# Prologue of a raw-Bass graph network kernel reordered around per-chunk input loads, with the engine loops unrolled in Python

A Trainium2 kernel in raw Bass, reviewed for correctness before it was run.

## The reference

~~~python
import numpy as np
import jax
import jax.numpy as jnp
def _softmax(x, axis=-1):
    return jax.nn.softmax(x, axis=axis)
def _gelu(x):
    return jax.nn.gelu(x, approximate=True)
def _silu(x):
    return jax.nn.silu(x)
def _sigmoid(x):
    return jax.nn.sigmoid(x)
def _layernorm(x, axis=-1, eps=1e-05):
    m = jnp.mean(x, axis=axis, keepdims=True)
    v = jnp.var(x, axis=axis, keepdims=True)
    return (x - m) / jnp.sqrt(v + eps)
def _scatter_add(tgt, idx, src, axis=0):
    return tgt.at[idx].add(src)
def _segment_sum(src, seg, n):
    return jax.ops.segment_sum(src, seg, n)
kernel_name = 'mk_adj_resnorm_d2_adj_r2_897307'
def setup_inputs(seed: int=0):
    np.random.seed(seed)
    _w = jnp.asarray
    def _rec_inputs():
        import jax
        import jax.numpy as jnp
        _gk = jax.random.key(seed)
        x = -0.000929 + 1 * jax.random.normal(jax.random.fold_in(_gk, 1), (4096, 128), jnp.float32)
        _a = jax.random.bernoulli(jax.random.fold_in(_gk, 2), 0.00195312, (4096, 4096))
        _a = jnp.logical_or(_a, jnp.eye(4096, dtype=bool))
        _af = _a.astype(jnp.float32)
        _af = _af * jax.random.uniform(jax.random.fold_in(_gk, 3), (4096, 4096), jnp.float32, 0.05, 1)
        adj = _af
        return (x, adj)
    x, adj = _rec_inputs()
    def _L0_gnn_setup():
        import jax, jax.numpy as jnp
        import numpy as np
        NEG_SLOPE = 0.01
        N_U, N_V = (4096, 4096)
        U_F, V_F = (128, 128)
        HIDS = [128, 128]
        NUM_ROUNDS = 3
        def _glorot(key, fan_in, fan_out):
            lim = np.sqrt(6.0 / (fan_in + fan_out)).astype(np.float32)
            return jax.random.uniform(key, (fan_in, fan_out), jnp.float32, -lim, lim)
        def _mlp(x, W1, b1, W2, b2, W3, b3):
            a = jax.nn.leaky_relu
            x = a(x @ W1 + b1, NEG_SLOPE)
            x = a(x @ W2 + b2, NEG_SLOPE)
            return a(x @ W3 + b3, NEG_SLOPE)
        key = jax.random.key(seed)
        ks = jax.random.split(key, 12)
        inp = {'u_node_feats': jax.random.normal(ks[0], (N_U, U_F), jnp.float32), 'v_node_feats': jax.random.normal(ks[1], (N_V, V_F), jnp.float32), 'uv_adj_mat': jax.random.uniform(ks[2], (N_V, N_U), jnp.float32), 'vu_adj_mat': jax.random.uniform(ks[3], (N_U, N_V), jnp.float32)}
        dims_uv = [U_F] + HIDS + [V_F]
        dims_vu = [V_F] + HIDS + [U_F]
        k = 4
        for tag, dims in (('uv', dims_uv), ('vu', dims_vu)):
            for i in range(3):
                inp[f'{tag}_W{i + 1}'] = _glorot(ks[k], dims[i], dims[i + 1])
                k += 1
                inp[f'{tag}_b{i + 1}'] = jnp.zeros((dims[i + 1],), jnp.float32)
        return inp
    _L0_gnn_all = _L0_gnn_setup()
    _L0_gnn_in = {k: v for k, v in _L0_gnn_all.items() if k in ('v_node_feats', 'uv_W1', 'uv_b1', 'uv_W2', 'uv_b2', 'uv_W3', 'uv_b3', 'vu_W1', 'vu_b1', 'vu_W2', 'vu_b2', 'vu_W3', 'vu_b3')}
    del _L0_gnn_all
    def _L1_gnn_setup():
        import jax, jax.numpy as jnp
        import numpy as np
        N = 5000
        IN_C = 128
        OUT_C = 128
        key = jax.random.key(seed)
        k1, k2, k3 = jax.random.split(key, 3)
        x = jax.random.normal(k1, (N, IN_C), dtype=jnp.float32)
        edge_index = jax.random.uniform(k2, (N, N), dtype=jnp.float32)
        limit = float(np.sqrt(6.0 / (IN_C + OUT_C)))
        weight = jax.random.uniform(k3, (IN_C, OUT_C), dtype=jnp.float32, minval=-limit, maxval=limit)
        return {'x': x, 'edge_index': edge_index, 'weight': weight}
    _L1_gnn_all = _L1_gnn_setup()
    _L1_gnn_in = {k: v for k, v in _L1_gnn_all.items() if k in ('weight',)}
    del _L1_gnn_all
    return {'x': x, 'adj': adj, 'L0_gnn_v_node_feats': _L0_gnn_in['v_node_feats'], 'L0_gnn_uv_W1': _L0_gnn_in['uv_W1'], 'L0_gnn_uv_b1': _L0_gnn_in['uv_b1'], 'L0_gnn_uv_W2': _L0_gnn_in['uv_W2'], 'L0_gnn_uv_b2': _L0_gnn_in['uv_b2'], 'L0_gnn_uv_W3': _L0_gnn_in['uv_W3'], 'L0_gnn_uv_b3': _L0_gnn_in['uv_b3'], 'L0_gnn_vu_W1': _L0_gnn_in['vu_W1'], 'L0_gnn_vu_b1': _L0_gnn_in['vu_b1'], 'L0_gnn_vu_W2': _L0_gnn_in['vu_W2'], 'L0_gnn_vu_b2': _L0_gnn_in['vu_b2'], 'L0_gnn_vu_W3': _L0_gnn_in['vu_W3'], 'L0_gnn_vu_b3': _L0_gnn_in['vu_b3'], 'L1_gnn_weight': _L1_gnn_in['weight']}
def reference(x, adj, L0_gnn_v_node_feats, L0_gnn_uv_W1, L0_gnn_uv_b1, L0_gnn_uv_W2, L0_gnn_uv_b2, L0_gnn_uv_W3, L0_gnn_uv_b3, L0_gnn_vu_W1, L0_gnn_vu_b1, L0_gnn_vu_W2, L0_gnn_vu_b2, L0_gnn_vu_W3, L0_gnn_vu_b3, L1_gnn_weight):
    import jax
    import jax.numpy as jnp
    def _L0_gnn_ref(u_node_feats, v_node_feats, uv_adj_mat, vu_adj_mat, uv_W1, uv_b1, uv_W2, uv_b2, uv_W3, uv_b3, vu_W1, vu_b1, vu_W2, vu_b2, vu_W3, vu_b3):
        import jax, jax.numpy as jnp
        import numpy as np
        NEG_SLOPE = 0.01
        N_U, N_V = (4096, 4096)
        U_F, V_F = (128, 128)
        HIDS = [128, 128]
        NUM_ROUNDS = 3
        def _glorot(key, fan_in, fan_out):
            lim = np.sqrt(6.0 / (fan_in + fan_out)).astype(np.float32)
            return jax.random.uniform(key, (fan_in, fan_out), jnp.float32, -lim, lim)
        def _mlp(x, W1, b1, W2, b2, W3, b3):
            a = jax.nn.leaky_relu
            x = a(x @ W1 + b1, NEG_SLOPE)
            x = a(x @ W2 + b2, NEG_SLOPE)
            return a(x @ W3 + b3, NEG_SLOPE)
        u, v = (u_node_feats, v_node_feats)
        for _ in range(NUM_ROUNDS):
            v = _mlp(uv_adj_mat @ u, uv_W1, uv_b1, uv_W2, uv_b2, uv_W3, uv_b3)
            u = _mlp(vu_adj_mat @ v, vu_W1, vu_b1, vu_W2, vu_b2, vu_W3, vu_b3)
        return v
    def _L1_gnn_ref(x, edge_index, weight):
        import jax, jax.numpy as jnp
        import numpy as np
        N = 5000
        IN_C = 128
        OUT_C = 128
        support = jnp.matmul(x, weight)
        output = jnp.matmul(edge_index, support)
        return output
    x = _layernorm(x + _L0_gnn_ref(x, L0_gnn_v_node_feats, adj, adj, L0_gnn_uv_W1, L0_gnn_uv_b1, L0_gnn_uv_W2, L0_gnn_uv_b2, L0_gnn_uv_W3, L0_gnn_uv_b3, L0_gnn_vu_W1, L0_gnn_vu_b1, L0_gnn_vu_W2, L0_gnn_vu_b2, L0_gnn_vu_W3, L0_gnn_vu_b3), axis=-1)
    x = _layernorm(x + _L1_gnn_ref(x, adj, L1_gnn_weight), axis=-1)
    return x
_drawn_inputs = setup_inputs
def setup_inputs(seed=0):
    import zlib
    import numpy as np
    out = dict(_drawn_inputs(seed))
    spreads = {'L0_gnn_uv_b1': (0.0, 0.1),
     'L0_gnn_uv_b2': (0.0, 0.1),
     'L0_gnn_uv_b3': (0.0, 0.1),
     'L0_gnn_vu_b1': (0.0, 0.1),
     'L0_gnn_vu_b2': (0.0, 0.1),
     'L0_gnn_vu_b3': (0.0, 0.1)}
    factors = {}
    for name, (base, spread) in spreads.items():
        noise = np.random.default_rng([zlib.crc32(name.encode()), seed]).standard_normal(out[name].shape)
        drawn = base * np.exp(spread * noise) if base else spread * noise
        out[name] = jnp.asarray(drawn.astype(out[name].dtype))
    for name, factor in factors.items():
        out[name] = (out[name] * factor).astype(out[name].dtype)
    return out
~~~

## The kernel before

This version passed the check below.

~~~python
from contextlib import ExitStack
import concourse.bass as bass
from concourse import mybir
F32 = mybir.dt.float32
F32R = mybir.dt.float32r
ALU = mybir.AluOpType
ACT = mybir.ActivationFunctionType
N = 4096
D = 128
CHUNK = 512
CHUNKS = N // CHUNK
BLOCKS = N // D
GROUPS = 8
PER_GROUP = BLOCKS // GROUPS
GROUP = PER_GROUP * CHUNK
SLOTS = 4
LEAD = SLOTS - 1
KEPT = 2
ROUND_TRIPS = 2
PRODUCTS = 2 * ROUND_TRIPS + 2
STEPS = PRODUCTS * CHUNKS
NORM_STEP = (PRODUCTS - 2) * CHUNKS
LAST_STEP = (PRODUCTS - 1) * CHUNKS
SLOPE = 0.01
EPS = 1e-5
WEIGHTS = ["uv_W1", "uv_W2", "uv_W3", "vu_W1", "vu_W2", "vu_W3", "gcn_W"]
BIASES = ["uv_b1", "uv_b2", "uv_b3", "vu_b1", "vu_b2", "vu_b3"]
LAYER_2_AT, LAYER_3_AT, PROJECT_AT = 1, 3, 5
NORM_LAYER_2_AT, NORM_LAYER_3_AT, NORM_CENTER_AT, NORM_VAR_AT, NORM_PROJECT_AT, NORM_SPREAD_AT = 1, 2, 4, 5, 6, 6
LAST_CENTER_AT, LAST_VAR_AT, LAST_SPREAD_AT = 1, 2, 5
def gnn_kernel(nc, adj, x_t, weights, biases, out_t):
    with ExitStack() as ctx:
        def sbuf(name, shape, dtype=F32):
            return ctx.enter_context(nc.sbuf_tensor(name, shape, dtype))
        def psum(name, shape):
            return ctx.enter_context(nc.psum_tensor(name, shape, F32))
        def sem(name):
            return ctx.enter_context(nc.semaphore(name))
        raw = [sbuf(f"raw{s}", [D, GROUP]) for s in range(SLOTS)]
        kept = [sbuf(f"kept{k}", [D, GROUP]) for k in range(KEPT)]
        high = [sbuf(f"high{s}", [D, GROUP], F32R) for s in range(SLOTS)]
        low = [sbuf(f"low{s}", [D, GROUP], F32R) for s in range(SLOTS)]
        p_high = [sbuf(f"p_high{i}", [D, N], F32R) for i in range(2)]
        p_low = [sbuf(f"p_low{i}", [D, N], F32R) for i in range(2)]
        resid = sbuf("resid", [D, N])
        w = {name: sbuf(f"w_{name}", [D, D]) for name in WEIGHTS}
        b = {name: sbuf(f"b_{name}", [D, 1]) for name in BIASES}
        average = sbuf("average", [D, 1])
        centering = sbuf("centering", [D, D])
        identity = sbuf("identity", [D, D])
        ones = sbuf("ones", [D, D])
        eps = sbuf("eps", [D, 1])
        z = sbuf("z", [D, CHUNK])
        h = sbuf("h", [D, CHUNK])
        centered = sbuf("centered", [D, CHUNK])
        squared = sbuf("squared", [D, CHUNK])
        repeated = squared
        std = sbuf("std", [D, CHUNK // D])
        rstd = sbuf("rstd", [D, CHUNK // D])
        normed = [z, sbuf("normed1", [D, CHUNK])]
        acc = [psum(f"acc{i}", [D, CHUNK]) for i in range(2)]
        layer = psum("layer", [D, CHUNK])
        proj = [psum(f"proj{i}", [D, CHUNK]) for i in range(2)]
        minus_mean = psum("minus_mean", [D, CHUNK])
        var = psum("var", [D, CHUNK])
        spread = psum("spread", [D, CHUNK])
        x_loaded = [sem("x_loaded_first"), sem("x_loaded_rest")]
        kept_loaded = [sem(f"kept_loaded{k}") for k in range(KEPT)]
        consts_loaded = sem("consts_loaded")
        consts_set = sem("consts_set")
        raw_loaded = [sem(f"raw_loaded{s}") for s in range(SLOTS)]
        high_ready = sem("high_ready")
        low_ready = sem("low_ready")
        group_used = sem("group_used")
        z_ready = sem("z_ready")
        h_ready = sem("h_ready")
        layer_done = sem("layer_done")
        proj_done = sem("proj_done")
        p_high_ready = sem("p_high_ready")
        p_low_ready = sem("p_low_ready")
        sum_ready = sem("sum_ready")
        center_done = sem("center_done")
        centered_ready = sem("centered_ready")
        squared_ready = sem("squared_ready")
        var_done = sem("var_done")
        std_ready = sem("std_ready")
        rstd_ready = sem("rstd_ready")
        repeated_ready = sem("repeated_ready")
        spread_done = sem("spread_done")
        normed_ready = sem("normed_ready")
        out_stored = [sem(f"out_stored{i}") for i in range(2)]
        last_stored = [sem(f"last_stored{i}") for i in range(2)]
        CONSTS_SET = 7
        N_CONSTS = 16 * (len(WEIGHTS) - 1 + len(BIASES))
        IN_CHUNK = CHUNK // D
        X_FIRST = 2 * CHUNK
        FIRST_SPLITS = 2
        def blocks_of(chunk):
            return bass.ds(chunk * CHUNK, CHUNK)
        def block_of(chunk, j):
            return bass.ds(chunk * CHUNK + j * D, D)
        def block_in(tile, j):
            return tile[:, j * D:(j + 1) * D]
        def loads_of(product, chunk, g):
            passes = g % SLOTS >= SLOTS - KEPT
            per_product = CHUNKS * GROUPS // SLOTS - (1 if passes else 0)
            passed = 1 if passes and not (isinstance(chunk, int) and chunk == 0 and g < GROUPS) else 0
            return product * per_product + (chunk * (GROUPS // SLOTS) + g // SLOTS + 1 - passed)
        def kept_of(chunk, g):
            return kept[g - GROUPS + KEPT] if (isinstance(chunk, int) and chunk == 0
                                               and GROUPS - KEPT <= g < GROUPS) else None
        def split_ahead(split, product, chunk, first, last):
            for g in range(first + LEAD, last + LEAD):
                split((product * CHUNKS + chunk) * GROUPS + g, g % SLOTS,
                      loads_of(product, chunk, g), kept_of(chunk, g))
        block = ctx.enter_context(nc.Block())
        @block.sync
        def _(sp):
            sp.dma_start(w["uv_W1"][:], weights["uv_W1"]).then_inc(x_loaded[0], 16)
            sp.dma_start(resid[:, 0:X_FIRST], x_t[:, 0:X_FIRST]).then_inc(x_loaded[0], 16)
            def load(group, chunk, g):
                if not isinstance(group, int) or group >= SLOTS:
                    sp.wait_ge(low_ready, group - SLOTS + 1)
                sp.dma_start(raw[g % SLOTS][:], adj[chunk, g]).then_inc(raw_loaded[g % SLOTS], 16)
            sp.dma_start(resid[:, X_FIRST:], x_t[:, X_FIRST:]).then_inc(x_loaded[1], 16)
            for g in range(GROUPS - KEPT):
                load(g, 0, g)
            for k in range(KEPT):
                sp.dma_start(kept[k][:], adj[0, GROUPS - KEPT + k]).then_inc(kept_loaded[k], 16)
            with sp.Fori(1, CHUNKS) as c:
                for g in range(GROUPS):
                    load(c * GROUPS + g, bass.ds(c, 1), g)
            with sp.Fori(1, PRODUCTS) as product:
                for g in range(GROUPS - KEPT):
                    load(product * CHUNKS * GROUPS + g, 0, g)
                with sp.Fori(1, CHUNKS) as c:
                    for g in range(GROUPS):
                        load((product * CHUNKS + c) * GROUPS + g, bass.ds(c, 1), g)
            for c in (CHUNKS - 2, CHUNKS - 1):
                sp.wait_ge(normed_ready, CHUNKS + c + 1)
                sp.dma_start(out_t[c], normed[c % 2][:]).then_inc(last_stored[c % 2], 16)
            for i in range(2):
                sp.wait_ge(last_stored[i], 16)
        @block.gpsimd
        def _(pool):
            nc.gpsimd.memset(average[:], 1.0 / D).then_inc(consts_set, 1)
            nc.gpsimd.memset(eps[:], EPS).then_inc(consts_set, 1)
            nc.gpsimd.memset(ones[:], 1.0).then_inc(consts_set, 1)
            nc.gpsimd.memset(identity[:], 0.0).then_inc(consts_set, 1)
            nc.gpsimd.memset(centering[:], -1.0 / D).then_inc(consts_set, 1)
            pool.wait_ge(consts_set, 5)
            for matrix, diagonal_value in ((identity, 1.0), (centering, 1.0 - 1.0 / D)):
                nc.gpsimd.affine_select(out=matrix[:], in_=matrix[:], compare_op=ALU.not_equal,
                                        fill=diagonal_value, base=0, pattern=[[-1, D]],
                                        channel_multiplier=1).then_inc(consts_set, 1)
            for name in WEIGHTS[1:]:
                pool.dma_start(w[name][:], weights[name]).then_inc(consts_loaded, 16)
            for name in BIASES:
                pool.dma_start(b[name][:], biases[name]).then_inc(consts_loaded, 16)
            with pool.Fori(0, CHUNKS - 3, 2) as c:
                for i in range(2):
                    pool.wait_ge(normed_ready, CHUNKS + c + i + 1)
                    pool.dma_start(out_t[bass.ds(c + i, 1)], normed[i][:]).then_inc(out_stored[i], 16)
            for i in range(2):
                pool.wait_ge(out_stored[i], 16 * (CHUNKS // 2 - 1))
        @block.scalar
        def _(act):
            def split(group, slot, loads, kept_tile):
                if kept_tile is None:
                    act.wait_ge(raw_loaded[slot], loads * 16)
                elif isinstance(group, int):
                    act.wait_ge(kept_loaded[kept.index(kept_tile)], 16)
                if not isinstance(group, int) or group >= SLOTS:
                    act.wait_ge(group_used, group - SLOTS + 1)
                source = raw[slot] if kept_tile is None else kept_tile
                nc.scalar.activation(high[slot][:], source[:], ACT.Copy).then_inc(high_ready, 1)
            def project_high(step, chunk, side, parity):
                act.wait_ge(proj_done, CHUNKS + step + 1)
                nc.scalar.activation(p_high[parity][:, blocks_of(chunk)], proj[side][:],
                                     ACT.Copy).then_inc(p_high_ready, 1)
            def first_bias(step, side, way):
                act.wait_ge(group_used, (step + 1) * GROUPS)
                nc.scalar.activation(z[:], acc[side][:], ACT.Identity,
                                     bias=b[f"{way}_b1"][:]).then_inc(z_ready, 1)
            def later_bias(step, k, way):
                act.wait_ge(layer_done, step * 2 + k - 1)
                nc.scalar.activation(z[:], layer[:], ACT.Identity,
                                     bias=b[f"{way}_b{k}"][:]).then_inc(z_ready, 1)
            def squares(n):
                act.wait_ge(center_done, n + 1)
                nc.scalar.activation(squared[:], minus_mean[:], ACT.Square).then_inc(squared_ready, 1)
                nc.scalar.activation(centered[:], minus_mean[:], ACT.Copy).then_inc(centered_ready, 1)
            def deviation(n):
                act.wait_ge(var_done, n + 1)
                nc.scalar.activation(std[:], var[:, 0:IN_CHUNK], ACT.Sqrt, bias=eps[:]).then_inc(std_ready, 1)
            def repeat_deviation(n):
                act.wait_ge(rstd_ready, n + 1)
                for j in range(IN_CHUNK):
                    last = nc.scalar.activation(block_in(repeated, j), ones[:], ACT.Copy,
                                                scale=rstd[:, j:j + 1])
                last.then_inc(repeated_ready, 1)
            def project_norm_high(step, chunk, side):
                act.wait_ge(rstd_ready, step - NORM_STEP + 1)
                act.wait_ge(proj_done, CHUNKS + step + 1)
                for j in range(IN_CHUNK):
                    last = nc.scalar.activation(p_high[1][:, block_of(chunk, j)], block_in(proj[side], j),
                                                ACT.Copy, scale=rstd[:, j:j + 1])
                last.then_inc(p_high_ready, 1)
            def round_tail(step, running, chunk, side, way, parity):
                def ahead(first, last):
                    split_ahead(split, *running, first, last)
                first_bias(step, side, way)
                ahead(0, LAYER_2_AT + 1)
                later_bias(step, 2, way)
                ahead(LAYER_2_AT + 1, LAYER_3_AT + 1)
                later_bias(step, 3, way)
                ahead(LAYER_3_AT + 1, PROJECT_AT + 1)
                project_high(step, chunk, side, parity)
                ahead(PROJECT_AT + 1, GROUPS)
            def norm_tail(step, running, chunk, side):
                n = step - NORM_STEP
                def ahead(first, last):
                    split_ahead(split, *running, first, last)
                first_bias(step, side, "uv")
                ahead(0, NORM_LAYER_2_AT + 1)
                later_bias(step, 2, "uv")
                ahead(NORM_LAYER_2_AT + 1, NORM_LAYER_3_AT + 1)
                later_bias(step, 3, "uv")
                ahead(NORM_LAYER_3_AT + 1, NORM_CENTER_AT + 1)
                squares(n)
                ahead(NORM_CENTER_AT + 1, NORM_VAR_AT + 1)
                deviation(n)
                ahead(NORM_VAR_AT + 1, NORM_PROJECT_AT + 1)
                repeat_deviation(n)
                project_norm_high(step, chunk, side)
                ahead(NORM_PROJECT_AT + 1, GROUPS)
            def last_tail(step, chunk, side, splits):
                n = step - NORM_STEP
                def ahead(first, last):
                    split_ahead(split, PRODUCTS - 1, chunk + 1, first, min(last, splits))
                ahead(0, LAST_CENTER_AT + 1)
                squares(n)
                ahead(LAST_CENTER_AT + 1, LAST_VAR_AT + 1)
                deviation(n)
                ahead(LAST_VAR_AT + 1, LAST_SPREAD_AT)
                repeat_deviation(n)
                ahead(LAST_SPREAD_AT, GROUPS)
            for c in range(CHUNKS):
                project_high(c - CHUNKS, c, c % 2, 0)
                if c >= CHUNKS - 2 * FIRST_SPLITS and c % 2:
                    g = (c + 1 - CHUNKS) // 2 + FIRST_SPLITS - 1
                    split(g, g % SLOTS, loads_of(0, 0, g), kept_of(0, g))
            for g in range(FIRST_SPLITS, GROUPS + LEAD):
                split(g, g % SLOTS, loads_of(0, 0, g), kept_of(0, g))
            act.wait_ge(consts_loaded, N_CONSTS)
            act.wait_ge(consts_set, CONSTS_SET)
            with act.Fori(0, ROUND_TRIPS) as trip:
                for i, way in enumerate(("uv", "vu")):
                    product = trip * 2 + i
                    with act.Fori(0, CHUNKS - 3, 2) as c:
                        for side in range(2):
                            round_tail(product * CHUNKS + c + side, (product, c + side + 1), c + side,
                                       side, way, 1 - i)
                    round_tail(product * CHUNKS + CHUNKS - 2, (product, CHUNKS - 1), CHUNKS - 2, 0, way, 1 - i)
                    round_tail(product * CHUNKS + CHUNKS - 1, (product + 1, 0), CHUNKS - 1, 1, way, 1 - i)
            with act.Fori(0, CHUNKS - 3, 2) as c:
                for side in range(2):
                    norm_tail(NORM_STEP + c + side, (PRODUCTS - 2, c + side + 1), c + side, side)
            norm_tail(LAST_STEP - 2, (PRODUCTS - 2, CHUNKS - 1), CHUNKS - 2, 0)
            norm_tail(LAST_STEP - 1, (PRODUCTS - 1, 0), CHUNKS - 1, 1)
            with act.Fori(0, CHUNKS - 3, 2) as c:
                for side in range(2):
                    last_tail(LAST_STEP + c + side, c + side, side, GROUPS)
            last_tail(STEPS - 2, CHUNKS - 2, 0, GROUPS - LEAD)
            last_tail(STEPS - 1, CHUNKS - 1, 1, 0)
        @block.vector
        def _(dve):
            def split(group, slot, loads, kept_tile):
                dve.wait_ge(high_ready, group + 1)
                if not isinstance(group, int) or group >= SLOTS:
                    dve.wait_ge(group_used, group - SLOTS + 1)
                source = raw[slot] if kept_tile is None else kept_tile
                nc.vector.tensor_tensor(low[slot][:], source[:], high[slot][:].bitcast(F32),
                                        ALU.subtract).then_inc(low_ready, 1)
            def leaky(step, k):
                dve.wait_ge(z_ready, step * 3 + k)
                nc.vector.scalar_tensor_tensor(out=h[:], in0=z[:], scalar=SLOPE, in1=z[:],
                                               op0=ALU.mult, op1=ALU.max).then_inc(h_ready, 1)
            def project_low(step, chunk, side, parity):
                dve.wait_ge(p_high_ready, CHUNKS + step + 1)
                nc.vector.tensor_tensor(p_low[parity][:, blocks_of(chunk)], proj[side][:],
                                        p_high[parity][:, blocks_of(chunk)].bitcast(F32),
                                        ALU.subtract).then_inc(p_low_ready, 1)
            def add_resid(step, chunk):
                dve.wait_ge(h_ready, step * 3 + 3)
                nc.vector.tensor_tensor(h[:], h[:], resid[:, blocks_of(chunk)],
                                        ALU.add).then_inc(sum_ready, 1)
            def add_resid_last(step, chunk, side):
                dve.wait_ge(group_used, (step + 1) * GROUPS)
                nc.vector.tensor_tensor(h[:], acc[side][:], resid[:, blocks_of(chunk)],
                                        ALU.add).then_inc(sum_ready, 1)
            def invert(n):
                dve.wait_ge(std_ready, n + 1)
                nc.vector.reciprocal(rstd[:], std[:]).then_inc(rstd_ready, 1)
            def project_norm_low(step, chunk, side):
                dve.wait_ge(rstd_ready, step - NORM_STEP + 1)
                dve.wait_ge(p_high_ready, CHUNKS + step + 1)
                for j in range(IN_CHUNK):
                    last = nc.vector.scalar_tensor_tensor(
                        out=p_low[1][:, block_of(chunk, j)], in0=block_in(proj[side], j),
                        scalar=rstd[:, j:j + 1], in1=p_high[1][:, block_of(chunk, j)].bitcast(F32),
                        op0=ALU.mult, op1=ALU.subtract)
                last.then_inc(p_low_ready, 1)
            def norm(n, target):
                dve.wait_ge(spread_done, n + 1)
                dve.wait_ge(centered_ready, n + 1)
                nc.vector.tensor_tensor(target, centered[:], spread[:], ALU.mult).then_inc(normed_ready, 1)
            def round_tail(step, running, chunk, side, parity):
                def ahead(first, last):
                    split_ahead(split, *running, first, last)
                leaky(step, 1)
                ahead(0, LAYER_2_AT + 1)
                leaky(step, 2)
                ahead(LAYER_2_AT + 1, LAYER_3_AT + 1)
                leaky(step, 3)
                ahead(LAYER_3_AT + 1, PROJECT_AT + 1)
                project_low(step, chunk, side, parity)
                ahead(PROJECT_AT + 1, GROUPS)
            def norm_tail(step, running, chunk, side):
                n = step - NORM_STEP
                def ahead(first, last):
                    split_ahead(split, *running, first, last)
                leaky(step, 1)
                ahead(0, NORM_LAYER_2_AT + 1)
                leaky(step, 2)
                ahead(NORM_LAYER_2_AT + 1, NORM_LAYER_3_AT + 1)
                leaky(step, 3)
                add_resid(step, chunk)
                ahead(NORM_LAYER_3_AT + 1, NORM_VAR_AT + 1)
                invert(n)
                ahead(NORM_VAR_AT + 1, NORM_PROJECT_AT + 1)
                project_norm_low(step, chunk, side)
                ahead(NORM_PROJECT_AT + 1, NORM_SPREAD_AT + 1)
                norm(n, resid[:, blocks_of(chunk)])
                ahead(NORM_SPREAD_AT + 1, GROUPS)
            def last_tail(step, chunk, side, splits):
                n = step - NORM_STEP
                def ahead(first, last):
                    split_ahead(split, PRODUCTS - 1, chunk + 1, first, min(last, splits))
                add_resid_last(step, chunk, side)
                ahead(0, LAST_VAR_AT + 1)
                invert(n)
                ahead(LAST_VAR_AT + 1, LAST_SPREAD_AT + 1)
                if not isinstance(chunk, int) or chunk >= 2:
                    dve.wait_ge(out_stored[side], (chunk - side) * 8)
                norm(n, normed[side][:])
                ahead(LAST_SPREAD_AT + 1, GROUPS)
            for c in range(CHUNKS):
                project_low(c - CHUNKS, c, c % 2, 0)
                if c >= CHUNKS - 2 * FIRST_SPLITS and c % 2:
                    g = (c + 1 - CHUNKS) // 2 + FIRST_SPLITS - 1
                    split(g, g % SLOTS, loads_of(0, 0, g), kept_of(0, g))
            for g in range(FIRST_SPLITS, GROUPS + LEAD):
                split(g, g % SLOTS, loads_of(0, 0, g), kept_of(0, g))
            with dve.Fori(0, ROUND_TRIPS) as trip:
                for i in range(2):
                    product = trip * 2 + i
                    with dve.Fori(0, CHUNKS - 3, 2) as c:
                        for side in range(2):
                            round_tail(product * CHUNKS + c + side, (product, c + side + 1), c + side,
                                       side, 1 - i)
                    round_tail(product * CHUNKS + CHUNKS - 2, (product, CHUNKS - 1), CHUNKS - 2, 0, 1 - i)
                    round_tail(product * CHUNKS + CHUNKS - 1, (product + 1, 0), CHUNKS - 1, 1, 1 - i)
            with dve.Fori(0, CHUNKS - 3, 2) as c:
                for side in range(2):
                    norm_tail(NORM_STEP + c + side, (PRODUCTS - 2, c + side + 1), c + side, side)
            norm_tail(LAST_STEP - 2, (PRODUCTS - 2, CHUNKS - 1), CHUNKS - 2, 0)
            norm_tail(LAST_STEP - 1, (PRODUCTS - 1, 0), CHUNKS - 1, 1)
            dve.wait_ge(normed_ready, CHUNKS)
            for side in range(2):
                last_tail(LAST_STEP + side, side, side, GROUPS)
            with dve.Fori(2, CHUNKS - 3, 2) as c:
                for side in range(2):
                    last_tail(LAST_STEP + c + side, c + side, side, GROUPS)
            last_tail(STEPS - 2, CHUNKS - 2, 0, GROUPS - LEAD)
            last_tail(STEPS - 1, CHUNKS - 1, 1, 0)
        @block.tensor
        def _(pe):
            def dense(weight, step, k):
                pe.wait_ge(h_ready, step * 3 + k - 1)
                nc.tensor.matmul(layer[:], weight[:], h[:], start=True,
                                 stop=True).then_inc(layer_done, 1)
            def project(step, weight, side, source):
                for j in range(CHUNK // D):
                    last = nc.tensor.matmul(proj[side][:, j * D:(j + 1) * D], source[:, j * D:(j + 1) * D],
                                            weight[:], start=True, stop=True)
                last.then_inc(proj_done, 1)
            def round_project(step, weight, side):
                pe.wait_ge(h_ready, step * 3 + 3)
                pe.wait_ge(p_low_ready, step + CHUNKS - 1)
                project(step, weight, side, h)
            def center(n):
                pe.wait_ge(sum_ready, n + 1)
                nc.tensor.matmul(minus_mean[:], centering[:], h[:], start=True,
                                 stop=True).then_inc(center_done, 1)
            def variance(n):
                pe.wait_ge(squared_ready, n + 1)
                for j in range(IN_CHUNK):
                    last = nc.tensor.matmul(var[:, j:j + 1], block_in(squared, j), average[:],
                                            start=True, stop=True)
                last.then_inc(var_done, 1)
            def norm_project(step, side):
                pe.wait_ge(centered_ready, step - NORM_STEP + 1)
                pe.wait_ge(p_low_ready, step + CHUNKS - 1)
                project(step, w["gcn_W"], side, centered)
            def spread_deviation(n):
                pe.wait_ge(repeated_ready, n + 1)
                for j in range(IN_CHUNK):
                    done = nc.tensor.transpose(block_in(spread, j), block_in(repeated, j), identity[:])
                done.then_inc(spread_done, 1)
            def multiply(step, side, parity, first, last, opens):
                for g in range(first, last):
                    slot = g % SLOTS
                    if opens:
                        pe.wait_ge(p_low_ready, step + g + 1)
                    pe.wait_ge(low_ready, step * GROUPS + g + 1)
                    for j in range(PER_GROUP):
                        at = (g * PER_GROUP + j) * D
                        columns = slice(j * CHUNK, (j + 1) * CHUNK)
                        for i, (part, adj_part) in enumerate(((p_low, high), (p_high, high), (p_high, low))):
                            done = nc.tensor.matmul(
                                acc[side][:], part[parity][:, at:at + D], adj_part[slot][:, columns],
                                start=(g == 0 and j == 0 and i == 0),
                                stop=(g == GROUPS - 1 and j == PER_GROUP - 1 and i == 2))
                    done.then_inc(group_used, 1)
            def round_step(step, side, parity, way, following, opens=False):
                def groups(first, last):
                    multiply(step, side, parity, first, last, opens)
                groups(0, LAYER_2_AT + 1)
                dense(w[f"{way}_W2"], step - 1, 2)
                groups(LAYER_2_AT + 1, LAYER_3_AT + 1)
                dense(w[f"{way}_W3"], step - 1, 3)
                groups(LAYER_3_AT + 1, PROJECT_AT + 1)
                round_project(step - 1, w[f"{following}_W1"], 1 - side)
                groups(PROJECT_AT + 1, GROUPS)
            def norm_step(step, side, parity, opens=False):
                n = step - 1 - NORM_STEP
                def groups(first, last):
                    multiply(step, side, parity, first, last, opens)
                groups(0, NORM_LAYER_2_AT + 1)
                dense(w["uv_W2"], step - 1, 2)
                groups(NORM_LAYER_2_AT + 1, NORM_LAYER_3_AT + 1)
                dense(w["uv_W3"], step - 1, 3)
                groups(NORM_LAYER_3_AT + 1, NORM_CENTER_AT + 1)
                center(n)
                groups(NORM_CENTER_AT + 1, NORM_VAR_AT + 1)
                variance(n)
                groups(NORM_VAR_AT + 1, NORM_PROJECT_AT + 1)
                norm_project(step - 1, 1 - side)
                groups(NORM_PROJECT_AT + 1, NORM_SPREAD_AT + 1)
                spread_deviation(n)
                groups(NORM_SPREAD_AT + 1, GROUPS)
            def last_step(step, side, parity):
                n = step - 1 - NORM_STEP
                def groups(first, last):
                    multiply(step, side, parity, first, last, False)
                groups(0, LAST_CENTER_AT + 1)
                center(n)
                groups(LAST_CENTER_AT + 1, LAST_VAR_AT + 1)
                variance(n)
                groups(LAST_VAR_AT + 1, LAST_SPREAD_AT + 1)
                spread_deviation(n)
                groups(LAST_SPREAD_AT + 1, GROUPS)
            def project_x(c):
                if c >= 2:
                    pe.wait_ge(p_low_ready, c - 1)
                if c * CHUNK == X_FIRST:
                    pe.wait_ge(x_loaded[1], 16)
                project(c - CHUNKS, w["uv_W1"], c % 2, resid[:, c * CHUNK:(c + 1) * CHUNK])
            pe.wait_ge(x_loaded[0], 32)
            for c in range(CHUNKS):
                project_x(c)
            multiply(0, 0, 0, 0, GROUPS, True)
            pe.wait_ge(consts_loaded, N_CONSTS)
            pe.wait_ge(consts_set, CONSTS_SET)
            with pe.Fori(0, ROUND_TRIPS) as trip:
                for i, (way, following) in enumerate((("uv", "vu"), ("vu", "uv"))):
                    start = (trip * 2 + i) * CHUNKS
                    with pe.Fori(1, CHUNKS - 2, 2) as c:
                        round_step(start + c, 1, i, way, following)
                        round_step(start + c + 1, 0, i, way, following)
                    round_step(start + CHUNKS - 1, 1, i, way, following)
                    round_step(start + CHUNKS, 0, 1 - i, way, following, opens=True)
            with pe.Fori(1, CHUNKS - 2, 2) as c:
                norm_step(NORM_STEP + c, 1, 0)
                norm_step(NORM_STEP + c + 1, 0, 0)
            norm_step(NORM_STEP + CHUNKS - 1, 1, 0)
            norm_step(LAST_STEP, 0, 1, opens=True)
            with pe.Fori(1, CHUNKS - 2, 2) as c:
                last_step(LAST_STEP + c, 1, 1)
                last_step(LAST_STEP + c + 1, 0, 1)
            last_step(STEPS - 1, 1, 1)
            n = STEPS - 1 - NORM_STEP
            center(n)
            variance(n)
            spread_deviation(n)
_WEIGHTS = {"uv_W1": "L0_gnn_uv_W1", "uv_W2": "L0_gnn_uv_W2", "uv_W3": "L0_gnn_uv_W3",
            "vu_W1": "L0_gnn_vu_W1", "vu_W2": "L0_gnn_vu_W2", "vu_W3": "L0_gnn_vu_W3",
            "gcn_W": "L1_gnn_weight"}
_BIASES = {"uv_b1": "L0_gnn_uv_b1", "uv_b2": "L0_gnn_uv_b2", "uv_b3": "L0_gnn_uv_b3",
           "vu_b1": "L0_gnn_vu_b1", "vu_b2": "L0_gnn_vu_b2", "vu_b3": "L0_gnn_vu_b3"}
def kernel(**inputs):
    import numpy as _np
    import concourse.bacc as _bacc
    from concourse.bass_utils import run_bass_kernel_spmd as _run
    nc = _bacc.Bacc("TRN2", target_bir_lowering=False, num_devices=1)
    arrays = {}
    def put(name, array):
        arrays[name] = _np.ascontiguousarray(array)
        return nc.dram_tensor(name, arrays[name].shape, F32, kind="ExternalInput").ap()
    adj = _np.asarray(inputs["adj"]).reshape(CHUNKS, CHUNK, GROUPS, PER_GROUP, D)
    adj = put("adj_dram", adj.transpose(0, 2, 4, 3, 1).reshape(CHUNKS, GROUPS, D, GROUP))
    x_t = put("x_t_dram", _np.asarray(inputs["x"]).T)
    weights = {k: put(f"{k}_dram", inputs[v]) for k, v in _WEIGHTS.items()}
    biases = {k: put(f"{k}_dram", _np.asarray(inputs[v]).reshape(D, 1)) for k, v in _BIASES.items()}
    out_t = nc.dram_tensor("out_t_dram", (CHUNKS, D, CHUNK), F32, kind="ExternalOutput").ap()
    gnn_kernel(nc, adj, x_t, weights, biases, out_t)
    r = _run(nc, [arrays], core_ids=[0])
    got = r.results[0]["out_t_dram"]
    return _np.ascontiguousarray(got.transpose(0, 2, 1).reshape(N, D))
~~~

## The change

The change starts the first adjacency product earlier. The input arrives in eight chunks, each with its own semaphore, interleaved with the first adjacency groups. TensorE multiplies group g as soon as chunk g is projected and split, and projects chunk g + 2 in between. All hardware `Fori` loops become Python loops, so every semaphore target and address is a constant and no engine pays for branches or register arithmetic.

~~~diff
--- before.py
+++ after.py
@@ -63,9 +63,9 @@
         proj = [psum(f"proj{i}", [D, CHUNK]) for i in range(2)]
         minus_mean = psum("minus_mean", [D, CHUNK])
         var = psum("var", [D, CHUNK])
         spread = psum("spread", [D, CHUNK])
-        x_loaded = [sem("x_loaded_first"), sem("x_loaded_rest")]
+        x_loaded = [sem(f"x_loaded{c}") for c in range(CHUNKS)]
         kept_loaded = [sem(f"kept_loaded{k}") for k in range(KEPT)]
         consts_loaded = sem("consts_loaded")
         consts_set = sem("consts_set")
         raw_loaded = [sem(f"raw_loaded{s}") for s in range(SLOTS)]
@@ -92,10 +92,8 @@
         last_stored = [sem(f"last_stored{i}") for i in range(2)]
         CONSTS_SET = 7
         N_CONSTS = 16 * (len(WEIGHTS) - 1 + len(BIASES))
         IN_CHUNK = CHUNK // D
-        X_FIRST = 2 * CHUNK
-        FIRST_SPLITS = 2
         def blocks_of(chunk):
             return bass.ds(chunk * CHUNK, CHUNK)
         def block_of(chunk, j):
             return bass.ds(chunk * CHUNK + j * D, D)
@@ -116,27 +114,32 @@
         block = ctx.enter_context(nc.Block())
         @block.sync
         def _(sp):
             sp.dma_start(w["uv_W1"][:], weights["uv_W1"]).then_inc(x_loaded[0], 16)
-            sp.dma_start(resid[:, 0:X_FIRST], x_t[:, 0:X_FIRST]).then_inc(x_loaded[0], 16)
+            def load_x(c):
+                sp.dma_start(resid[:, blocks_of(c)], x_t[:, blocks_of(c)]).then_inc(x_loaded[c], 16)
             def load(group, chunk, g):
                 if not isinstance(group, int) or group >= SLOTS:
                     sp.wait_ge(low_ready, group - SLOTS + 1)
                 sp.dma_start(raw[g % SLOTS][:], adj[chunk, g]).then_inc(raw_loaded[g % SLOTS], 16)
-            sp.dma_start(resid[:, X_FIRST:], x_t[:, X_FIRST:]).then_inc(x_loaded[1], 16)
-            for g in range(GROUPS - KEPT):
+            for g in range(SLOTS):
+                load_x(g)
+                load(g, 0, g)
+            for c in range(SLOTS, CHUNKS):
+                load_x(c)
+            for g in range(SLOTS, GROUPS - KEPT):
                 load(g, 0, g)
             for k in range(KEPT):
                 sp.dma_start(kept[k][:], adj[0, GROUPS - KEPT + k]).then_inc(kept_loaded[k], 16)
-            with sp.Fori(1, CHUNKS) as c:
+            for c in range(1, CHUNKS):
                 for g in range(GROUPS):
-                    load(c * GROUPS + g, bass.ds(c, 1), g)
-            with sp.Fori(1, PRODUCTS) as product:
+                    load(c * GROUPS + g, c, g)
+            for product in range(1, PRODUCTS):
                 for g in range(GROUPS - KEPT):
                     load(product * CHUNKS * GROUPS + g, 0, g)
-                with sp.Fori(1, CHUNKS) as c:
+                for c in range(1, CHUNKS):
                     for g in range(GROUPS):
-                        load((product * CHUNKS + c) * GROUPS + g, bass.ds(c, 1), g)
+                        load((product * CHUNKS + c) * GROUPS + g, c, g)
             for c in (CHUNKS - 2, CHUNKS - 1):
                 sp.wait_ge(normed_ready, CHUNKS + c + 1)
                 sp.dma_start(out_t[c], normed[c % 2][:]).then_inc(last_stored[c % 2], 16)
             for i in range(2):
@@ -156,12 +159,12 @@
             for name in WEIGHTS[1:]:
                 pool.dma_start(w[name][:], weights[name]).then_inc(consts_loaded, 16)
             for name in BIASES:
                 pool.dma_start(b[name][:], biases[name]).then_inc(consts_loaded, 16)
-            with pool.Fori(0, CHUNKS - 3, 2) as c:
+            for c in range(0, CHUNKS - 3, 2):
                 for i in range(2):
                     pool.wait_ge(normed_ready, CHUNKS + c + i + 1)
-                    pool.dma_start(out_t[bass.ds(c + i, 1)], normed[i][:]).then_inc(out_stored[i], 16)
+                    pool.dma_start(out_t[c + i], normed[i][:]).then_inc(out_stored[i], 16)
             for i in range(2):
                 pool.wait_ge(out_stored[i], 16 * (CHUNKS // 2 - 1))
         @block.scalar
         def _(act):
@@ -246,30 +249,28 @@
                 repeat_deviation(n)
                 ahead(LAST_SPREAD_AT, GROUPS)
             for c in range(CHUNKS):
                 project_high(c - CHUNKS, c, c % 2, 0)
-                if c >= CHUNKS - 2 * FIRST_SPLITS and c % 2:
-                    g = (c + 1 - CHUNKS) // 2 + FIRST_SPLITS - 1
-                    split(g, g % SLOTS, loads_of(0, 0, g), kept_of(0, g))
-            for g in range(FIRST_SPLITS, GROUPS + LEAD):
+                split(c, c % SLOTS, loads_of(0, 0, c), kept_of(0, c))
+            for g in range(GROUPS, GROUPS + LEAD):
                 split(g, g % SLOTS, loads_of(0, 0, g), kept_of(0, g))
             act.wait_ge(consts_loaded, N_CONSTS)
             act.wait_ge(consts_set, CONSTS_SET)
-            with act.Fori(0, ROUND_TRIPS) as trip:
+            for trip in range(0, ROUND_TRIPS):
                 for i, way in enumerate(("uv", "vu")):
                     product = trip * 2 + i
-                    with act.Fori(0, CHUNKS - 3, 2) as c:
+                    for c in range(0, CHUNKS - 3, 2):
                         for side in range(2):
                             round_tail(product * CHUNKS + c + side, (product, c + side + 1), c + side,
                                        side, way, 1 - i)
                     round_tail(product * CHUNKS + CHUNKS - 2, (product, CHUNKS - 1), CHUNKS - 2, 0, way, 1 - i)
                     round_tail(product * CHUNKS + CHUNKS - 1, (product + 1, 0), CHUNKS - 1, 1, way, 1 - i)
-            with act.Fori(0, CHUNKS - 3, 2) as c:
+            for c in range(0, CHUNKS - 3, 2):
                 for side in range(2):
                     norm_tail(NORM_STEP + c + side, (PRODUCTS - 2, c + side + 1), c + side, side)
             norm_tail(LAST_STEP - 2, (PRODUCTS - 2, CHUNKS - 1), CHUNKS - 2, 0)
             norm_tail(LAST_STEP - 1, (PRODUCTS - 1, 0), CHUNKS - 1, 1)
-            with act.Fori(0, CHUNKS - 3, 2) as c:
+            for c in range(0, CHUNKS - 3, 2):
                 for side in range(2):
                     last_tail(LAST_STEP + c + side, c + side, side, GROUPS)
             last_tail(STEPS - 2, CHUNKS - 2, 0, GROUPS - LEAD)
             last_tail(STEPS - 1, CHUNKS - 1, 1, 0)
@@ -356,31 +357,29 @@
                 norm(n, normed[side][:])
                 ahead(LAST_SPREAD_AT + 1, GROUPS)
             for c in range(CHUNKS):
                 project_low(c - CHUNKS, c, c % 2, 0)
-                if c >= CHUNKS - 2 * FIRST_SPLITS and c % 2:
-                    g = (c + 1 - CHUNKS) // 2 + FIRST_SPLITS - 1
-                    split(g, g % SLOTS, loads_of(0, 0, g), kept_of(0, g))
-            for g in range(FIRST_SPLITS, GROUPS + LEAD):
+                split(c, c % SLOTS, loads_of(0, 0, c), kept_of(0, c))
+            for g in range(GROUPS, GROUPS + LEAD):
                 split(g, g % SLOTS, loads_of(0, 0, g), kept_of(0, g))
-            with dve.Fori(0, ROUND_TRIPS) as trip:
+            for trip in range(0, ROUND_TRIPS):
                 for i in range(2):
                     product = trip * 2 + i
-                    with dve.Fori(0, CHUNKS - 3, 2) as c:
+                    for c in range(0, CHUNKS - 3, 2):
                         for side in range(2):
                             round_tail(product * CHUNKS + c + side, (product, c + side + 1), c + side,
                                        side, 1 - i)
                     round_tail(product * CHUNKS + CHUNKS - 2, (product, CHUNKS - 1), CHUNKS - 2, 0, 1 - i)
                     round_tail(product * CHUNKS + CHUNKS - 1, (product + 1, 0), CHUNKS - 1, 1, 1 - i)
-            with dve.Fori(0, CHUNKS - 3, 2) as c:
+            for c in range(0, CHUNKS - 3, 2):
                 for side in range(2):
                     norm_tail(NORM_STEP + c + side, (PRODUCTS - 2, c + side + 1), c + side, side)
             norm_tail(LAST_STEP - 2, (PRODUCTS - 2, CHUNKS - 1), CHUNKS - 2, 0)
             norm_tail(LAST_STEP - 1, (PRODUCTS - 1, 0), CHUNKS - 1, 1)
             dve.wait_ge(normed_ready, CHUNKS)
             for side in range(2):
                 last_tail(LAST_STEP + side, side, side, GROUPS)
-            with dve.Fori(2, CHUNKS - 3, 2) as c:
+            for c in range(2, CHUNKS - 3, 2):
                 for side in range(2):
                     last_tail(LAST_STEP + c + side, c + side, side, GROUPS)
             last_tail(STEPS - 2, CHUNKS - 2, 0, GROUPS - LEAD)
             last_tail(STEPS - 1, CHUNKS - 1, 1, 0)
@@ -473,31 +472,32 @@
                 groups(LAST_SPREAD_AT + 1, GROUPS)
             def project_x(c):
                 if c >= 2:
                     pe.wait_ge(p_low_ready, c - 1)
-                if c * CHUNK == X_FIRST:
-                    pe.wait_ge(x_loaded[1], 16)
+                pe.wait_ge(x_loaded[c], 32 if c == 0 else 16)
                 project(c - CHUNKS, w["uv_W1"], c % 2, resid[:, c * CHUNK:(c + 1) * CHUNK])
-            pe.wait_ge(x_loaded[0], 32)
-            for c in range(CHUNKS):
-                project_x(c)
-            multiply(0, 0, 0, 0, GROUPS, True)
+            project_x(0)
+            project_x(1)
+            for g in range(GROUPS):
+                multiply(0, 0, 0, g, g + 1, True)
+                if g + 2 < CHUNKS:
+                    project_x(g + 2)
             pe.wait_ge(consts_loaded, N_CONSTS)
             pe.wait_ge(consts_set, CONSTS_SET)
-            with pe.Fori(0, ROUND_TRIPS) as trip:
+            for trip in range(0, ROUND_TRIPS):
                 for i, (way, following) in enumerate((("uv", "vu"), ("vu", "uv"))):
                     start = (trip * 2 + i) * CHUNKS
-                    with pe.Fori(1, CHUNKS - 2, 2) as c:
+                    for c in range(1, CHUNKS - 2, 2):
                         round_step(start + c, 1, i, way, following)
                         round_step(start + c + 1, 0, i, way, following)
                     round_step(start + CHUNKS - 1, 1, i, way, following)
                     round_step(start + CHUNKS, 0, 1 - i, way, following, opens=True)
-            with pe.Fori(1, CHUNKS - 2, 2) as c:
+            for c in range(1, CHUNKS - 2, 2):
                 norm_step(NORM_STEP + c, 1, 0)
                 norm_step(NORM_STEP + c + 1, 0, 0)
             norm_step(NORM_STEP + CHUNKS - 1, 1, 0)
             norm_step(LAST_STEP, 0, 1, opens=True)
-            with pe.Fori(1, CHUNKS - 2, 2) as c:
+            for c in range(1, CHUNKS - 2, 2):
                 last_step(LAST_STEP + c, 1, 1)
                 last_step(LAST_STEP + c + 1, 0, 1)
             last_step(STEPS - 1, 1, 1)
             n = STEPS - 1 - NORM_STEP
~~~

## The check

The check is the build for the chip, then a run in the instruction-level simulator with its race detector on. The run must end, and the outputs must be finite and agree with the reference within bounds. The ways it can end:

A. it passes
B. a data race: two accesses to the same memory (SBUF, PSUM or DRAM) that nothing orders, a PSUM bank conflict among them
C. a semaphore race: a wait that different increments can meet, or an increment or clear that is not ordered with a wait and can change what the wait sees
D. deadlock or hang: instructions wait on each other for ever, whether the build finds the cycle, the simulator stops, or the run times out
E. NaN or inf turns up in an output or on the way
F. wrong values: finite, but they differ from the reference by more than the check allows
G. a read of memory that was never written or still holds another tile's data, or an access out of bounds
H. the build refuses the kernel: no space, an operand or instruction that the hardware rules do not allow, or a check of the builder such as low-precision accumulation
I. the chip stops the program with an error

## The review, before the run

**Prologue liveness (highest risk).** TensorE now runs P0, P1, M0, P2, M1, P3, … M5, P7, M6, M7. ScalarE and VectorE alternate projection c with split c.
- `multiply(0, 0, 0, g, g + 1, True)` needs `p_low_ready >= g + 1` and `low_ready >= g + 1`.
- Projection g on ScalarE needs `proj_done >= g + 1`. For g >= 2, P(g) sits behind M(g-2), so the dependency always points to a lower group.
- Split c for c >= 4 needs `group_used >= c - 3`, which M(c-4) supplies. TensorE reaches it before P(c-2).
- SP issues groups 0 to 3 and all eight x chunks without a wait. Group 4 waits for `low_ready >= 1` and group 5 for 2. The kept loads follow, then group 8 with `low_ready >= 5`.
- Splits 8, 9 and 10 need `group_used` 5, 6 and 7, all from prologue multiplies.

No cycle remains.

**`x_loaded`.** Semaphore 0 collects the `uv_W1` and x chunk 0 loads and is waited at 32, so both must land. The others get one DMA each and are waited at 16. This matches the DMA page of the Trainium skill, where only the full count means that the data has landed. VectorE reads and rewrites `resid` much later. It is ordered behind the loads by TensorE's wait, `proj_done`, and `p_high_ready`.

**`proj` banks.** P(c) overwrites `proj[c % 2]` after `pe.wait_ge(p_low_ready, c - 1)`. That count means VectorE has finished chunk c-2, and VectorE had waited for ScalarE's read through `p_high_ready`. No engine reads the bank while TensorE writes it.

**Open accumulation in `acc[0]`.** Projections with `start=True` now fall between its matmuls. By the Trainium skill's PSUM page, a start clears bits only in its own 2 KiB bank. The eight PSUM tensors are each 512 fp32 wide, hence one bank each. The `start` and `stop` conditions still fire once each, at g = 0 and g = 7.

**`p_high`, `p_low`.** Group g covers columns g*512 to g*512+511, exactly chunk g, so `p_low_ready >= g + 1` is enough. VectorE had already waited for the matching `p_high`.

**`high`, `low`, `raw` reuse.** The waits are unchanged. Slots are rewritten after `group_used >= group - 3`, and `raw` is reloaded after `low_ready >= group - 3`.

**Integer branches after unrolling.** `loads_of` and `kept_of` test `isinstance(chunk, int) and chunk == 0`, so newly integral chunks could take another branch. The unrolled calls pass `c + side + 1` or `chunk + 1`, never 0. Product 0, chunk 1, g = 3 gives 2 + 0 + 1 - 1 = 2 loads, and slot 3 has received groups 3 and 11. The g = 10 prologue split also gives 2, from groups 2 and 10. Across a product edge, product p, chunk 7, g = 8 gives 16p + 17, the first load of product p + 1. Later products gain a wait on `kept_loaded >= 16`, which has long been met.

**Loop ranges.** `range(0, 5, 2)` gives 0, 2, 4 and `range(1, 6, 2)` gives 1, 3, 5, with the same epilogues. The step counts still cover 48 steps.

**Output reuse.** VectorE waits `(chunk - side) * 8`, that is 16, 32, 48 for pairs 2, 4, 6. The pool stores three chunks per side and ends at 48. A second store on one semaphore cannot start before the first is waited for, because `normed_ready` follows that wait.

**Other rolled-loop hazards.** `z`, `h`, `layer` and `squared` are ordered by semaphore chains, not by a branch. For example, `first_bias(step + 1)` waits for multiplies that follow `round_project(step)`.

**Build.** There are 39 named semaphores against the 256 on the core, of which some are reserved. SBUF is unchanged. `out_t[c + i]` and `adj[c, g]` use integer indexing that already appeared elsewhere. Waits as large as 1536 were already constants in the old epilogue.

**Numerics.** Arithmetic and accumulation order are the same.

The least trusted place is the alternating prologue across SP, ScalarE, VectorE and TensorE, but the counts close.

A 93%, B 2%, C 1%, D 2%, E 0.3%, F 0.6%, G 0.3%, H 0.6%, I 0.2%

Forecast: A

## The result

The version passed the check. It also gave the right result on a Trainium2 chip.

## Which parts matter

Each of these was run through the same check:

- the change without its part at lines 67 to 97 (from `x_loaded = [sem("x_loaded_first"), sem("x_loaded_rest")]`) of the kernel before: was refused by the build ("IndexError: list index out of range /   line 529, in kernel: gnn_kernel(nc, adj, x_t, weights, biases, out_t) /   line 117, in gnn_kernel: @block.sync")

## Why

The change holds because the new prologue orders of the engines that take part fit one another, and because the unrolled loops compute the same counts as before. The passing check decides the outcome. The details below come from reading the code.

**Prologue order.** TensorE runs P0, P1, M0, P2, M1 and so on, from `project_x(g + 2)` placed after `multiply(0, 0, 0, g, g + 1, True)`. ScalarE and VectorE run projection c and then `split(c, c % SLOTS, loads_of(0, 0, c), kept_of(0, c))`. From c = 4 a split waits for `group_used` of at least c - 3, which multiply c - 4 raises. In TensorE's order that multiply stands before P(c-2), so that wait points back to a lower group, and no prologue wait points to a later one.

The two reorderings need each other. Suppose ScalarE and VectorE kept the new order, while TensorE still ran all eight projections before the first multiply. On ScalarE, `split(4)` stands before `project_high` of chunk 5, and it waits for `group_used >= 1`. On TensorE, P7 would stand before M0, and it waits for `p_low_ready >= 6`, which needs that chunk-5 projection. ScalarE would wait for M0, and M0 would stand behind P7, a deadlock (not run).

**Input loads.** Each chunk of `resid` has its own semaphore, waited by `pe.wait_ge(x_loaded[c], 32 if c == 0 else 16)`. Chunk 0 shares its semaphore with `uv_W1`, so the full count is 32. A wait of 16 there could be met by a mixture of the two loads, and TensorE could read bytes that had not landed (not run).

The one run with a part left out bears on this place only. With the old semaphore list the build stopped with "IndexError: list index out of range" under `@block.sync`. By the code, `load_x(2)` indexes a list of two. It shows that list and loads must change together; it says nothing of ordering.

**PSUM.** Projections now fall between matmuls that accumulate in `acc[0]`. They write `proj[0]` and `proj[1]`. Eight PSUM tensors of 512 fp32 fill eight banks, and by the PSUM page of the Trainium skill a start flag clears bits only in its own bank. Had a projection shared the bank of `acc[0]`, on a chip its start would have dropped partial sums (not run). Reuse of a `proj` bank is held by `pe.wait_ge(p_low_ready, c - 1)`. VectorE raises that count after its own read, and it had waited for ScalarE's read through `p_high_ready`.

**Operand slots.** In step 0, `multiply` with `opens` waits for `p_low_ready` of g + 1 and `low_ready` of g + 1, and group g reads only the columns of chunk g. SP reloads a raw slot after `low_ready` of group - 3. Group 8, for example, waits for 5, which means split 4 has finished with slot 0. The kept loads stand before it in SP's order, so splits 6 and 7 are not starved.

**Unrolling.** `loads_of`, `kept_of` and `split` branch on `isinstance(..., int)`, so turning loop variables into integers could have changed the branch. Inside the unrolled loops over `c` the chunk passed is `c + side + 1` or `chunk + 1`, which is never 0, so no false kept tile appears; at a product edge it is the literal 0, as before. The only new effect of these tests is an extra wait for `kept_loaded` of 16 at the starts of later products, a value reached in the prologue. Had a chunk past the first been passed as 0, its splits of groups 6 and 7 would have read a kept tile instead of a raw slot, with wrong values (not run).

The evidence does not settle which of these waits has slack, since no run weakened one. No timing is shown, so the aim of an earlier start is unproven.

## On a chip

The result states that this version also gave the right output on a Trainium2 chip, so agreement there is shown for that run. What stays open is behaviour under other timings. One such case, partial semaphore counts from two loads on one semaphore, which the DMA page of the Trainium skill describes, the code closes on `x_loaded[0]` by waiting for 32. Speed rests on nothing shown.

## The review in hindsight

The forecast of A was right. The deciding step was the liveness argument: "For g >= 2, P(g) sits behind M(g-2), so the dependency always points to a lower group", joined with split c needing M(c-4). It compares code order on each engine with real counts, and so closes the likeliest failure of a reordered prologue.

The second useful step was the paragraph on integer branches. It noticed that unrolling changes what `isinstance(chunk, int)` returns, checked that no newly integral chunk is 0, and found the extra `kept_loaded` wait to be already met.

One gap is real but small. The Build paragraph counts semaphores and notes that SBUF is unchanged, but says nothing of the longer instruction streams. TensorE alone now carries 48 steps of 8 groups of 12 adjacency matmuls, 4608 in all, written out. The passing build and runs settled that; the review had not.

## What to carry to other kernels

When a prologue is interleaved, write down the order on every engine, follow each wait to the work that signals it and to all that stands before that work on its engine, and check that the chain does not come back to the waiting instruction; reordering one engine alone can close a cycle. When a hardware loop becomes a Python loop, look for code that branches on whether an index is an integer, and recompute the counts at the first trip, the last trip and the edge between products. When one semaphore becomes several, change the list, the loads and the waits together, and wait for the full count of every load that shares one.
